# A change to a kernel

A Trainium2 kernel in raw Bass. Each change is traced through the code before it is run; then its result is given, and at the end why.

## The inputs

From the reference program:

~~~python
kernel_name = 'mk_seq_preln_d1_jaxref_r8_47c918'
_drawn_inputs = setup_inputs
def setup_inputs(seed: int=0):
    np.random.seed(seed)
    _w = jnp.asarray
    def _L0_attn_setup():
        import jax, jax.numpy as jnp
        import numpy as np
        import math
        N_HEADS = 16
        def rotate_half(x):
            x1 = x[..., :x.shape[-1] // 2]
            x2 = x[..., x.shape[-1] // 2:]
            return jnp.concatenate([-x2, x1], axis=-1)
        key = jax.random.key(seed)
        ks = jax.random.split(key, 3)
        B, S, D = (2, 256, 256)
        x = jax.random.normal(ks[0], (B, S, D), dtype=jnp.float32)
        w_qkv = jax.random.normal(ks[1], (D, 3 * D), dtype=jnp.float32) * (1.0 / math.sqrt(D))
        b_qkv = jnp.zeros((3 * D,), dtype=jnp.float32)
        w_o = jax.random.normal(ks[2], (D, D), dtype=jnp.float32) * (1.0 / math.sqrt(D))
        b_o = jnp.zeros((D,), dtype=jnp.float32)
        return {'x': x, 'w_qkv': w_qkv, 'b_qkv': b_qkv, 'w_o': w_o, 'b_o': b_o}
    _L0_attn_in = _L0_attn_setup()
    def _L0_ffn_setup():
        import jax, jax.numpy as jnp
        import numpy as np
        B, S, D_IN, D_OUT = (4, 256, 256, 256)
        EPS = 1e-10
        key = jax.random.key(seed)
        kx, kw, kb = jax.random.split(key, 3)
        x = jax.random.normal(kx, (B, S, D_IN), dtype=jnp.float32)
        weight = jax.random.normal(kw, (D_OUT, D_IN), dtype=jnp.float32) * 0.02
        bias = jax.random.normal(kb, (D_OUT,), dtype=jnp.float32) * 0.02
        return {'x': x, 'weight': weight, 'bias': bias}
    _L0_ffn_in = _L0_ffn_setup()
    _d = {'L0_attn_x': _L0_attn_in['x'], 'L0_attn_w_qkv': _L0_attn_in['w_qkv'], 'L0_attn_b_qkv': _L0_attn_in['b_qkv'], 'L0_attn_w_o': _L0_attn_in['w_o'], 'L0_attn_b_o': _L0_attn_in['b_o'], 'L0_ffn_weight': _L0_ffn_in['weight'], 'L0_ffn_bias': _L0_ffn_in['bias']}
    _x0 = _d['L0_attn_x']
    _d['L0_attn_x'] = jax.random.normal(jax.random.fold_in(jax.random.key(seed), 1), (8, 256, 256), dtype=_x0.dtype)
    del _x0
    return _d
def setup_inputs(seed=0):
    import zlib
    import numpy as np
    out = dict(_drawn_inputs(seed))
    spreads = {'L0_attn_b_qkv': (0.0, 0.1), 'L0_attn_b_o': (0.0, 0.1)}
    factors = {'L0_ffn_bias': 2.938}
    for name, (base, spread) in spreads.items():
        noise = np.random.default_rng([zlib.crc32(name.encode()), seed]).standard_normal(out[name].shape)
        drawn = base * np.exp(spread * noise) if base else spread * noise
        out[name] = jnp.asarray(drawn.astype(out[name].dtype))
    for name, factor in factors.items():
        out[name] = (out[name] * factor).astype(out[name].dtype)
    return out
~~~

## The kernel

This version passes the check below. Parts that the changes do not touch are left out, as marked.

~~~python
from contextlib import ExitStack
import numpy as np
import concourse.bass as bass
from concourse import mybir
F32 = mybir.dt.float32
F32R = mybir.dt.float32r
BF16 = mybir.dt.bfloat16
ALU = mybir.AluOpType
ACT = mybir.ActivationFunctionType
AX = mybir.AxisListType
P = 128
B, S, D = 8, 256, 256
H, HD = 16, 16
T = S // P
C = D // P
HALF = HD // 2
# ... lines 17 to 23 stand in the diff
THIRDS = 3
SESSIONS = 2 * THIRDS
SLOTS = 3
EPS = 1e-5
TERNARY_EPS = 1e-10
MASKED = -9e15
WEIGHT_SCALE = (HD ** -0.5, 1.0, 1.0)
C_ID = 0
C_COS, C_SIN = C_ID + P, C_ID + P + S
C_Q = C_SIN + S
C_K = C_Q + S
C_MASK = C_K + S
C_SHIFT = C_MASK + ROWS
C_END = C_SHIFT + 2 * P - ROWS
def do(n, step, *args):
    if 0 <= n < B:
        step(n, *args)
# ... lines 41 to 45 left out
def wait(eng, sem, value):
    if value > 0:
        eng.wait_ge(sem, value)
def spread(ap, axis, n):
    ap = ap.unsqueeze(axis)
    shape = list(ap.shape)
    shape[axis] = n
    return ap.to_broadcast(shape)
def layer_kernel(nc, x, w_qkv, b_qk, b_v, w_o, b_o, w_f, b_f, consts, out):
    ctx = ExitStack()
    with ctx:
        def sb(name, shape, dt=F32):
            return ctx.enter_context(nc.sbuf_tensor(name, shape, dt))
        def sem(name):
            return ctx.enter_context(nc.semaphore(name))
        const = sb("const", [P, C_END])
        cos_tab = const[:, C_COS:C_SIN]
        sin_tab = const[:, C_SIN:C_Q]
        ident = const[:, C_ID:C_COS]
        shift_bf = sb("shift_bf", [P, 2 * P - ROWS], BF16)
        mask_bf = sb("mask_bf", [P, Q, ROWS], BF16)
# ... lines 67 to 83 left out
        zeros_bf = sb("zeros_bf", [P, 512], BF16)
        linear_bias = sb("linear_bias", [P, 2, D])
        attn_bias = sb("attn_bias", [P, D])
        xs = sb("xs", [P, B, T, D])
        stats = sb("stats", [P, T, 6])
        mean_var = sb("mean_var", [P, T, 2])
        rstd = sb("rstd", [P, 4, T])
        minus_half = sb("minus_half", [P, T])
        xn = sb("xn", [P, T, D])
        xn_h = sb("xn_h", [P, C, S], F32R)
        xn_l = sb("xn_l", [P, C, S], F32R)
# ... lines 95 to 105 stand in the diff
        attn = sb("attn", [P, T, H, HD])
        attn_h = sb("attn_h", [P, C, S], F32R)
        attn_l = sb("attn_l", [P, C, S], F32R)
        x_bias = sb("x_bias", [P, T, D])
        x2 = sb("x2", [P, T, D])
        x2_bias = sb("x2_bias", [P, T, D])
        stats2 = sb("stats2", [P, T, 6])
        mean_var2 = sb("mean_var2", [P, T, 2])
        rstd2 = sb("rstd2", [P, 4, T])
        xn2 = sb("xn2", [P, T, D])
        xn2_h = sb("xn2_h", [P, C, S], F32R)
        xn2_l = sb("xn2_l", [P, C, S], F32R)
# ... lines 118 to 122 left out
        scoret_ps = two_banks("scoret_ps")
        def score_banks(a, m):
            return scoret_ps if a == 0 and m % 2 else score_ps
        def scoret_banks(b, m):
            return score_ps if b == B - 1 and m % 2 else scoret_ps
# ... lines 128 to 131 left out
        ident_in, tables_in, rows_const_in, masks_in, bias_in, wo_in, wf_in, linear_bias_in = (
            sem(n) for n in ("ident_in", "tables_in", "rows_const_in", "masks_in", "bias_in", "wo_in", "wf_in", "linear_bias_in"))
        wqkv_in, rows_filled = sem("wqkv_in"), sem("rows_filled")
        x_in = [sem(f"x_in{n}") for n in range(B)]
        zeros_made, ones_made, half_made, v_ones_made = (
            sem(n) for n in ("zeros_made", "ones_made", "half_made", "v_ones_made"))
        masks_made, wh_made, wl_made = sem("masks_made"), sem("wh_made"), sem("wl_made")
        bias_cols_made, attn_bias_ps, attn_bias_made = (
            sem(n) for n in ("bias_cols_made", "attn_bias_ps", "attn_bias_made"))
        wf_step, wf_sum_ps, wf_ready = sem("wf_step"), sem("wf_sum_ps"), sem("wf_ready")
        stats_step, var_made = sem("stats_step"), sem("var_made")
        rstd_step, rstd_made = sem("rstd_step"), sem("rstd_made")
# ... lines 144 to 154 stand in the diff
        o_made = [sem(f"o_made{i}") for i in range(2)]
        ot_ps, rsum_made, attn_made = sem("ot_ps"), sem("rsum_made"), sem("attn_made")
        attnt_ps, attnh_made, attnl_made = sem("attnt_ps"), sem("attnh_made"), sem("attnl_made")
        woh_made, wol_made = sem("woh_made"), sem("wol_made")
        x_bias_made, x2_bias_made = sem("x_bias_made"), sem("x2_bias_made")
        proj_ps, x2_made = sem("proj_ps"), sem("x2_made")
        stats2_step, var2_made = sem("stats2_step"), sem("var2_made")
        rstd2_step, rstd2_made = sem("rstd2_step"), sem("rstd2_made")
        xn2_made, xn2t_ps = sem("xn2_made"), sem("xn2t_ps")
        xn2h_made, xn2l_made = sem("xn2h_made"), sem("xn2l_made")
        ffn_ps, y_made, y_out = sem("ffn_ps"), sem("y_made"), sem("y_out")
        TURNS = B + 3
        def score_third(m):
# ... lines 168 to 174 stand in the diff
            return (a0_ps, a1_ps)[part] if c == B - 1 else c_ps
        def tokens(c, part):
            ts = tiles(c, part)
            return slice(ts.start * P, ts.stop * P)
        def channels_first(c, part):
            n = len(tiles(c, part)) * P
            return part_bank(c, part)[:, 0:C * n].rearrange("p (c s) -> p c s", c=C)
        def tokens_first(c, part):
            n = len(tiles(c, part))
            return part_bank(c, part)[:, 0:n * D].rearrange("p (t d) -> p t d", t=n)
        GROUP_SESSIONS = (2, 3, 5, 6)
# ... lines 186 to 188 left out
        def _(sp):
            sp.dma_start(xs[:, 0], x[0].rearrange("(t p) d -> p t d", p=P)).then_inc(x_in[0], 16)
            sp.dma_start(ident, consts[:, C_ID:C_COS]).then_inc(ident_in, 16)
            sp.dma_start(const[:, C_COS:C_Q], consts[:, C_COS:C_Q]).then_inc(tables_in, 16)
            sp.dma_start(bias_in_qk[:], b_qk).then_inc(bias_in, 16)
            sp.dma_start(xs[:, 1], x[1].rearrange("(t p) d -> p t d", p=P)).then_inc(x_in[1], 16)
            sp.dma_start(const[:, C_Q:C_MASK], consts[:, C_Q:C_MASK]).then_inc(rows_const_in, 16)
            sp.dma_start(const[:, C_MASK:C_END], consts[:, C_MASK:C_END]).then_inc(masks_in, 16)
            sp.dma_start(wf[:], w_f.rearrange("(c p) n -> p c n", p=P)).then_inc(wf_in, 16)
            sp.dma_start(wo[:], w_o.rearrange("(c p) n -> p c n", p=P)).then_inc(wo_in, 16)
            sp.dma_start(bias_v[:], b_v).then_inc(bias_in, 16)
            for i, b in enumerate((b_o, b_f)):
                sp.dma_start(linear_bias[:, i, :],
# ... lines 202 to 217 stand in the diff
                sp.dma_start(out[c].rearrange("(t p) d -> p t d", p=P)[:, ts.start:ts.stop],
                             xs[:, c, ts.start:ts.stop]).then_inc(y_out, 16)
# ... lines 220 to 227 stand in the diff
        @block.gpsimd
        def _(pool):
            nc.gpsimd.memset(zeros_bf[:], 0.0).then_inc(zeros_made, 1)
            nc.gpsimd.memset(minus_half[:], -0.5).then_inc(half_made, 1)
            def inverse_deviation(dst, mv, step_sem, made_sem, n, ts):
                ts = slice(ts.start, ts.stop)
                nc.gpsimd.tensor_scalar(dst[:, 0, ts], mv[:, ts, 1], 1.0, EPS, ALU.mult, ALU.add).then_inc(step_sem, 1)
                nc.gpsimd.tensor_scalar(dst[:, 3, ts], mv[:, ts, 0], -1.0, None, ALU.mult).then_inc(step_sem, 1)
                wait(pool, step_sem, 3 * n + 1)
                nc.gpsimd.tensor_tensor(dst[:, 1, ts], dst[:, 0, ts], minus_half[:, ts], ALU.pow).then_inc(step_sem, 1)
                wait(pool, step_sem, 3 * n + 3)
                nc.gpsimd.tensor_tensor(dst[:, 2, ts], dst[:, 3, ts], dst[:, 1, ts], ALU.mult).then_inc(made_sem, 1)
            def deviation(z):
                wait(pool, var_made, z + 1)
                wait(pool, xn_made, z)
                if z == 0:
                    wait(pool, half_made, 1)
                inverse_deviation(rstd, mean_var, rstd_step, rstd_made, z, range(T))
            def deviation2(c, part):
                wait(pool, var2_made, c + part + 1)
                wait(pool, xn2_made, c)
                inverse_deviation(rstd2, mean_var2, rstd2_step, rstd2_made, c + part, tiles(c, part))
            def fill_constants():
                nc.gpsimd.memset(ones[:], 1.0).then_inc(ones_made, 1)
                for i in range(SLOTS):
# ... lines 253 to 261 stand in the diff
                blk = probs[m // THIRDS][:, m % THIRDS].rearrange("p g (h q) -> p (g h) q", h=len(heads))[:, :, 0:P]
                nc.gpsimd.affine_select(out=blk, in_=blk, compare_op=ALU.is_ge, fill=0.0, base=0,
                                        pattern=[[0, blk.shape[1]], [1, P]],
                                        channel_multiplier=-1).then_inc(causal_done, 1)
            def add_bias(c):
                if c == 0:
                    wait(pool, attn_bias_made, 1)
                wait(pool, x2_made, c)
                nc.gpsimd.tensor_tensor(x_bias[:], xs[:, c], spread(attn_bias[:], 1, T), ALU.add).then_inc(x_bias_made, 1)
            def add_bias2(c, part):
# ... lines 272 to 276 left out
                nc.gpsimd.tensor_tensor(x2_bias[:, ts.start:ts.stop], x2[:, ts.start:ts.stop],
                                        spread(linear_bias[:, 1], 1, len(ts)), ALU.add).then_inc(x2_bias_made, 1)
            for turn in range(TURNS):
                z, a, b, c = turn, turn - 1, turn - 2, turn - 3
                do(z, deviation)
                once(turn == 0, fill_constants)
                do(c, deviation2, 0)
                once(c == B - 1, deviation2, c, 1)
                do(b, causal, 0)
                do(c, add_bias2, 0)
# ... lines 287 to 293 stand in the diff
                do(b, causal, 5)
        @block.scalar
        def _(act):
            for c in range(C):
                act.dma_start(wqkv[:, c, :], w_qkv[c * P:(c + 1) * P, :]).then_inc(wqkv_in, 16)
            def high_weights(i):
                if i == 0:
                    act.wait_ge(wqkv_in, 32)
                cols = slice(i * D, (i + 1) * D)
# ... lines 303 to 310 stand in the diff
                                                scale=rs[:, 1, t:t + 1])
                last.then_inc(made, 1)
            def first_normalise(z):
                wait(act, rstd_made, z + 1)
                wait(act, xnt_ps, z)
                normalise(xn, xs[:, z], rstd, xn_made, range(T))
            def xn_high(z):
                wait(act, xnt_ps, z + 1)
                wait(act, v_ps, z)
                nc.scalar.copy(xn_h[:].rearrange("p c s -> p (c s)"), a0_ps[:]).then_inc(xnh_made, 1)
            def v_copy(z):
                wait(act, v_ps, z + 1)
# ... lines 323 to 333 stand in the diff
                wait(act, scoret_done, SESSIONS * b + m + 1)
                nc.scalar.activation(probs[m // THIRDS][:, m % THIRDS], scoret_banks(b, m)[:], ACT.Exp).then_inc(exp_done, 1)
            def o_copy(c, octet):
                wait(act, pv_done, G * c + 2 * octet + 2)
                nc.scalar.copy(o_t[c % 2][:, octet, :], pv_ps[:]).then_inc(o_made[octet], 1)
            def high_output_weights():
                act.wait_ge(wo_in, 16)
                nc.scalar.copy(wo_h[:], wo[:]).then_inc(woh_made, 1)
            def attn_high(c, part):
                wait(act, attnt_ps, c + part + 1)
                nc.scalar.copy(attn_h[:, :, tokens(c, part)], channels_first(c, part)).then_inc(attnh_made, 1)
            def second_normalise(c, part):
                wait(act, rstd2_made, c + part + 1)
                normalise(xn2, x2, rstd2, xn2_made, tiles(c, part))
            def xn2_high(c, part):
                wait(act, xn2t_ps, c + part + 1)
                nc.scalar.copy(xn2_h[:, :, tokens(c, part)], channels_first(c, part)).then_inc(xn2h_made, 1)
            for turn in range(TURNS):
                z, a, b, c = turn, turn - 1, turn - 2, turn - 3
# ... lines 353 to 359 stand in the diff
                once(turn < SLOTS, fill_rows, turn)
                once(turn == 1, high_output_weights)
                do(b, exps, 0)
                do(c, attn_high, 0)
                once(c == B - 1, attn_high, c, 1)
# ... lines 365 to 373 stand in the diff
                do(b, o_copy, 0)
                do(b, exps, 5)
        @block.vector
        def _(dve):
            def low_weights(i):
                dve.wait_ge(wh_made, i + 1)
                cols = slice(i * D, (i + 1) * D)
                nc.vector.scalar_tensor_tensor(w_l[:, :, cols], wqkv[:, :, cols], WEIGHT_SCALE[i],
                                               w_h[:, :, cols].bitcast(F32), ALU.mult, ALU.subtract).then_inc(wl_made, 1)
            def masks():
                dve.wait_ge(masks_in, 16)
                nc.vector.tensor_copy(shift_bf[:], const[:, C_SHIFT:C_END]).then_inc(masks_made, 1)
                nc.vector.tensor_copy(mask_bf[:], spread(const[:, C_MASK:C_SHIFT], 1, Q)).then_inc(masks_made, 1)
# ... lines 387 to 391 left out
            def bias_columns():
                dve.wait_ge(bias_in, 32)
                nc.vector.tensor_copy(bias_v_cols[:], spread(bias_v[:], 2, P)).then_inc(bias_cols_made, 1)
            def add_attn_bias():
                dve.wait_ge(attn_bias_ps, 1)
                dve.wait_ge(linear_bias_in, 32)
                nc.vector.tensor_tensor(attn_bias[:], c_ps[:, 0:D], linear_bias[:, 0], ALU.add).then_inc(attn_bias_made, 1)
            def ternary_sum():
                dve.wait_ge(wf_in, 16)
                nc.vector.tensor_reduce(wf_abs[:, 0:1], wf[:], AX.XY, ALU.add,
                                        apply_absolute_value=True).then_inc(wf_step, 1)
            def ternary_weights():
# ... lines 404 to 406 left out
                nc.vector.tensor_scalar(wf_scale[:, 1:2], wf_scale[:, 0:1], TERNARY_EPS, 0.5, ALU.add, ALU.mult)
                nc.vector.tensor_scalar(wf_scale[:, 2:3], wf_scale[:, 0:1], TERNARY_EPS, -0.5, ALU.add,
# ... lines 409 to 413 left out
                nc.vector.tensor_tensor(wf_t[:], wf_up[:], wf_down[:], ALU.subtract).then_inc(wf_ready, 1)
            def statistics(n, st, mv, src, step, made, ts):
                for t in ts:
                    nc.vector.bn_stats(st[:, t], src[:, t]).then_inc(step, 1)
                for t in ts:
                    wait(dve, step, T * n + t + 1)
                    last = nc.vector.bn_aggr(mv[:, t], st[:, t])
                last.then_inc(made, 1)
            def low_output_weights():
                dve.wait_ge(woh_made, 1)
                nc.vector.tensor_tensor(wo_l[:], wo[:], wo_h[:].bitcast(F32), ALU.subtract).then_inc(wol_made, 1)
            def first_statistics(z):
                wait(dve, x_in[z], 16)
                wait(dve, rstd_made, z)
                statistics(z, stats, mean_var, xs[:, z], stats_step, var_made, range(T))
            def xn_low(z):
                wait(dve, xnh_made, z + 1)
                nc.vector.tensor_tensor(xn_l[:].rearrange("p c s -> p (c s)"), a0_ps[:],
                                        xn_h[:].bitcast(F32).rearrange("p c s -> p (c s)"),
# ... lines 433 to 439 stand in the diff
                src = (a1_ps, a0_ps)[j]
                half = [src[:, e * S:(e + 1) * S] for e in range(2)]
                offset = [bias_qk[:, 2 * j + e:2 * j + e + 1] for e in range(2)]
                for e in range(2):
                    nc.vector.scalar_tensor_tensor(rope_c[:, j, e], half[e], offset[e], cos_tab, ALU.add, ALU.mult)
                for e in range(2):
# ... lines 446 to 456 stand in the diff
                wait(dve, maxt_ps, a)
                nc.vector.tensor_reduce(neg_max[:, t, first:first + 2, heads.start:heads.stop],
                                        score_banks(a, m)[:].rearrange("p g (h k) -> p g h k", k=keys),
                                        AX.X, ALU.max, negate=True).then_inc(max_done, 1)
            def normalise_attention(c, t):
                wait(dve, ot_ps, T * c + t + 1)
                wait(dve, attnt_ps, c)
                heads = ot_banks[t][:].rearrange("p (h n) -> p h n", h=H)
                nc.vector.reciprocal(rsum[:, t], heads[:, :, HD]).then_inc(rsum_made, 1)
                wait(dve, rsum_made, T * c + t + 1)
                nc.vector.tensor_tensor(attn[:, t], heads[:, :, 0:HD], spread(rsum[:, t], 2, HD),
                                        ALU.mult).then_inc(attn_made, 1)
            def attn_low(c, part):
                wait(dve, attnh_made, c + part + 1)
                nc.vector.tensor_tensor(attn_l[:, :, tokens(c, part)], channels_first(c, part),
                                        attn_h[:, :, tokens(c, part)].bitcast(F32), ALU.subtract).then_inc(attnl_made, 1)
            def residual(c, part):
# ... lines 474 to 477 left out
                ts = slice(tiles(c, part).start, tiles(c, part).stop)
                nc.vector.tensor_tensor(x2[:, ts], tokens_first(c, part), x_bias[:, ts], ALU.add).then_inc(x2_made, 1)
# ... lines 480 to 483 left out
            def xn2_low(c, part):
                wait(dve, xn2h_made, c + part + 1)
                wait(dve, ffn_ps, c)
                nc.vector.tensor_tensor(xn2_l[:, :, tokens(c, part)], channels_first(c, part),
                                        xn2_h[:, :, tokens(c, part)].bitcast(F32), ALU.subtract).then_inc(xn2l_made, 1)
            def output(c, part):
                wait(dve, ffn_ps, c + part + 1)
                wait(dve, x2_bias_made, c + part + 1)
                ts = slice(tiles(c, part).start, tiles(c, part).stop)
                nc.vector.scalar_tensor_tensor(xs[:, c, ts], tokens_first(c, part), wf_scale[:, 0:1], x2_bias[:, ts],
                                               ALU.mult, ALU.add).then_inc(y_made, 1)
            for turn in range(TURNS):
                z, a, b, c = turn, turn - 1, turn - 2, turn - 3
                do(z, first_statistics)
                once(turn == 0, low_weights, 0)
                once(turn == 0, low_weights, 1)
                do(c, normalise_attention, 0)
                do(c, normalise_attention, 1)
                do(z, xn_low)
# ... lines 503 to 508 stand in the diff
                do(c, attn_low, 0)
                once(c == B - 1, attn_low, c, 1)
                do(c, residual, 0)
                once(c == B - 1, residual, c, 1)
# ... lines 513 to 524 stand in the diff
                once(turn == 0, bias_columns)
                once(turn == 0, ternary_sum)
                once(turn == 1, low_output_weights)
                once(turn == 1, add_attn_bias)
                once(turn == 1, ternary_weights)
        @block.tensor
        def _(pe):
            mm = nc.tensor.matmul
            def transposed(dst, src, sig):
                for c in range(C):
                    for t in range(T):
                        last = nc.tensor.transpose(dst[:, c * S + t * P:c * S + (t + 1) * P],
                                                   src[:, t, c * P:(c + 1) * P], ident)
                last.then_inc(sig, 1)
            def keep_warm(n):
                for _ in range(n):
                    mm(c_ps[:], zeros_bf[:, 0:P], zeros_bf[:], start=True, stop=True)
# ... lines 542 to 544 left out
            def ternary_scale():
                pe.wait_ge(wf_step, 1)
                pe.wait_ge(ones_made, 1)
                mm(c_ps[:, D:D + 1], ones[:], wf_abs[:, 0:1], start=True, stop=True).then_inc(wf_sum_ps, 1)
            def value_bias():
                pe.wait_ge(bias_cols_made, 1)
                pe.wait_ge(wo_in, 16)
                for c in range(C):
                    last = mm(c_ps[:, 0:D], bias_v_cols[:, c, :], wo[:, c, :], start=c == 0, stop=c == C - 1)
                last.then_inc(attn_bias_ps, 1)
            def xn_transpose(z):
# ... lines 556 to 558 left out
                wait(pe, rope_mul, 2 * z)
                transposed(a0_ps, xn, xnt_ps)
            def qk_project(z, j):
# ... lines 562 to 566 left out
                for e in range(2):
                    cols = slice((2 * j + e) * P, (2 * j + e + 1) * P)
                    dst = (a1_ps, a0_ps)[j][:, e * S:(e + 1) * S]
                    for c in range(C):
                        mm(dst, w_h[:, c, cols], xn_h[:, c, :], start=c == 0, stop=False)
                        mm(dst, w_l[:, c, cols], xn_h[:, c, :], start=False, stop=False)
                        last = mm(dst, w_h[:, c, cols], xn_l[:, c, :], start=False, stop=c == C - 1)
                last.then_inc(qk_ps, 1)
            def v_project(z):
                wait(pe, rope_mul, 2 * z + 1)
                if z == 0:
                    wait(pe, wl_made, 3)
                cols = slice(2 * D, 3 * D)
                for t in range(T):
                    dst, toks = a1_ps[:, t * D:(t + 1) * D], slice(t * P, (t + 1) * P)
                    for c in range(C):
                        mm(dst, xn_h[:, c, toks], w_h[:, c, cols], start=c == 0, stop=False)
                        mm(dst, xn_h[:, c, toks], w_l[:, c, cols], start=False, stop=False)
                        last = mm(dst, xn_l[:, c, toks], w_h[:, c, cols], start=False, stop=c == C - 1)
# ... lines 586 to 615 stand in the diff
                    for gg in range(2):
                        step(n, m, gg, i)
# ... lines 618 to 651 stand in the diff
                for t in range(T):
                    last = nc.tensor.transpose(scoret_ps[0:H, 0, t * P:(t + 1) * P],
                                               neg_max[:, t].rearrange("p g u -> p (g u)"), ident)
                last.then_inc(maxt_ps, 1)
            def values(b, g):
                wait(pe, causal_done, SESSIONS * b + GROUP_SESSIONS[g])
                wait(pe, v_made, b + 1)
                if b == 0 and g == 0:
                    pe.wait_ge(v_ones_made, SLOTS)
                if g == 0:
                    wait(pe, attn_made, T * b)
                if g == 2:
                    wait(pe, o_made[0], b + 1)
                pr, e = probs[g // 2], g % 2
                base = (g % 2) * S
                for t in range(T):
# ... lines 668 to 676 stand in the diff
            def o_transpose(c):
                wait(pe, o_made[0], c + 1)
                wait(pe, o_made[1], c + 1)
                wait(pe, y_made, c)
                if c == 0:
                    pe.wait_ge(attn_bias_made, 1)
                    pe.wait_ge(wf_ready, 1)
                for t in range(T):
                    for g in range(G):
                        last = nc.tensor.transpose(
                            ot_banks[t][:, g * P:(g + 1) * P],
                            o_t[c % 2][:, g // 2, (g % 2) * S + t * P:(g % 2) * S + (t + 1) * P], ident)
                    last.then_inc(ot_ps, 1)
            def part_transposed(c, part, src, sig):
                ts = tiles(c, part)
                for k in range(C):
                    for t in ts:
                        last = nc.tensor.transpose(channels_first(c, part)[:, k, (t - ts.start) * P:(t - ts.start + 1) * P],
                                                   src[:, t, k * P:(k + 1) * P], ident)
                last.then_inc(sig, 1)
# ... lines 697 to 699 left out
            def attn_project(c, part):
# ... lines 701 to 703 left out
                for t in tiles(c, part):
                    dst, toks = tokens_first(c, part)[:, t - tiles(c, part).start], slice(t * P, (t + 1) * P)
                    for k in range(C):
                        mm(dst, attn_h[:, k, toks], wo_h[:, k, :], start=k == 0, stop=False)
                        mm(dst, attn_h[:, k, toks], wo_l[:, k, :], start=False, stop=False)
                        last = mm(dst, attn_l[:, k, toks], wo_h[:, k, :], start=False, stop=k == C - 1)
                last.then_inc(proj_ps, 1)
# ... lines 711 to 713 left out
            def ternary_linear(c, part):
                wait(pe, xn2l_made, c + part + 1)
                for t in tiles(c, part):
                    dst, toks = tokens_first(c, part)[:, t - tiles(c, part).start], slice(t * P, (t + 1) * P)
                    for k in range(C):
                        mm(dst, xn2_h[:, k, toks], wf_t[:, k, :], start=k == 0, stop=False)
                        last = mm(dst, xn2_l[:, k, toks], wf_t[:, k, :], start=False, stop=k == C - 1)
                last.then_inc(ffn_ps, 1)
# ... lines 722 to 751 left out
def constants():
    inv_freq = (np.float32(1.0) / np.float32(10000.0) ** (np.arange(0, HD, 2, dtype=np.float32) / np.float32(HD)))
    freq = inv_freq.astype(np.float32)[:, None] * np.arange(S, dtype=np.float32)[None, :]
    freq = freq[np.arange(P) // Q % HALF]
    for_x, for_rotated = np.sin(freq), np.cos(freq)
    table = np.zeros((P, C_END), np.float32)
    table[:, C_COS:C_SIN] = for_x
    table[:, C_SIN:C_Q] = for_rotated
    table[:, C_ID:C_COS] = np.eye(P, dtype=np.float32)
    row = np.arange(P)[:, None] % ROWS
    table[:, C_MASK:C_SHIFT] = np.where(np.arange(ROWS)[None, :] > row, np.float32(MASKED), np.float32(0))
    table[:, C_SHIFT:C_END] = np.arange(2 * P - ROWS)[None, :] == row + P - ROWS
    at = np.arange(S)
    for g in range(4):
        for t in range(T):
            for strip in range(1, STRIPS):
# ... lines 768 to 774 stand in the diff
    for part in range(2):
        for half in range(2):
            for row in range(P):
                g, i, u = row // ROWS, row // Q % HALF, row % Q
                h = 8 * (g // 2) + 4 * (u // 2) + 2 * (g % 2) + u % 2
                order.append(h * 3 * HD + part * HD + half * HALF + i)
    order += [h * 3 * HD + 2 * HD + d for h in range(H) for d in range(HD)]
    return np.array(order)
def kernel(**inputs):
    import concourse.bacc as bacc
# ... lines 785 to 801 left out
    args.append(nc.dram_tensor("out_y", (B, S, D), F32, kind="ExternalOutput").ap())
# ... lines 803 to 805 left out
~~~

## The check

Each version is built for the chip and then run in the instruction-level simulator with its race detector on. The run must end, and the outputs must be finite and agree with the reference within bounds. A version can fail by a data race, a semaphore race, a deadlock, NaN or inf, wrong values, a read of memory that it has not written, or a refusal by the build. The simulator fills memory that was never written with NaN and refuses most reads of bytes that still belong to an earlier tile.

## Change 1, to the kernel above

~~~diff
--- before.py
+++ after.py
@@ -17,7 +17,8 @@
 ROWS = 32
 STRIPS = P // ROWS
 STEP = ROWS // HALF
-MAX_ROW = ROWS - 1
+MASK_ROWS = ROWS - 2
+MOVES = 12
 Q = H // 4
 G = H // 4
 VW = 32
@@ -95,11 +96,13 @@
         rope_c = sb("rope_c", [P, 2, 2, S])
         rope_s = sb("rope_s", [P, 2, 2, S])
         roped = sb("roped", [P, 2, 2, S])
-        q_t = [sb(f"q_t{i}", [P, Q, S]) for i in range(SLOTS)]
-        k_t = [sb(f"k_t{i}", [P, Q, S]) for i in range(SLOTS)]
+        rope_h = sb("rope_h", [P, 2, 2, S], F32R)
+        rope_l = sb("rope_l", [P, 2, 2, S], F32R)
+        rows = [sb(f"rows{i}", [P, 2, 2, Q, S], F32R) for i in range(SLOTS)]
         v = [sb(f"v{i}", [P, T, H, VW]) for i in range(SLOTS)]
         neg_max = sb("neg_max", [P, T, 4, Q])
-        max_t = sb("max_t", [H, S])
+        max_h = sb("max_h", [H, S], F32R)
+        max_l = sb("max_l", [H, S], F32R)
         probs = [sb(f"probs{i}", [P, THIRDS, 2, 512]) for i in range(2)]
         o_t = [sb(f"o_t{i}", [P, 2, 512]) for i in range(2)]
         rsum = sb("rsum", [P, T, H])
@@ -144,11 +147,11 @@
         xn_made, xnt_ps, xnh_made, xnl_made = (sem(n) for n in ("xn_made", "xnt_ps", "xnh_made", "xnl_made"))
         qk_ps, v_ps, v_made = sem("qk_ps"), sem("v_ps"), sem("v_made")
         rope_mul = sem("rope_mul")
-        rope_made = [sem(f"rope_made{j}") for j in range(2)]
+        rope_made, roped_h, roped_l = ([sem(f"{n}{j}") for j in range(2)] for n in ("rope_made", "roped_h", "roped_l"))
         qk_scaled = sem("qk_scaled")
         qk_in = [sem(f"qk_in{i}") for i in range(SLOTS)]
         score_done, max_done = sem("score_done"), sem("max_done")
-        maxt_ps, maxt_made = sem("maxt_ps"), sem("maxt_made")
+        maxt_ps, maxh_made, maxl_made = sem("maxt_ps"), sem("maxh_made"), sem("maxl_made")
         max_rows = [sem(f"max_rows{i}") for i in range(SLOTS)]
         scoret_done, exp_done, causal_done = sem("scoret_done"), sem("exp_done"), sem("causal_done")
         pv_done = sem("pv_done")
@@ -168,7 +171,7 @@
             first = 2 * (1 - m // THIRDS)
             return (first, 0, range(Q), P) if m % THIRDS == 0 else (first, 1, range(2 * (m % THIRDS) - 2, 2 * (m % THIRDS)), S)
         def scoret_third(m):
-            return 2 * (m // THIRDS), m % THIRDS % 2, (range(0, 2), range(Q), range(2, Q))[m % THIRDS]
+            return 2 * (m // THIRDS), int(m % THIRDS == 0), (range(Q), range(0, 2), range(2, Q))[m % THIRDS]
         def tiles(c, part):
             return range(part, part + 1) if c == B - 1 else range(T)
         def part_bank(c, part):
@@ -202,16 +205,26 @@
                              b.rearrange("(a n) -> a n", a=1).to_broadcast([P, D])).then_inc(linear_bias_in, 16)
             for n in range(2, B):
                 sp.dma_start(xs[:, n], x[n].rearrange("(t p) d -> p t d", p=P)).then_inc(x_in[n], 16)
-            def spread_rows(z, j):
+            def move_high(z, j):
                 if z < SLOTS:
-                    wait(sp, rows_filled, 2 * (z + 1))
+                    wait(sp, rows_filled, z + 1)
                 wait(sp, scoret_done, SESSIONS * (z - SLOTS + 1))
+                wait(sp, roped_h[j], z + 1)
                 for e in range(2):
-                    wait(sp, rope_made[j], 2 * z + e + 1)
-                    sp.dma_start((q_t, k_t)[j][z % SLOTS][e:P:STEP, :, :], roped[:, j, e, :]).then_inc(qk_in[z % SLOTS], 16)
+                    for product, place in (((0, e), (1, e)), ((0, e), (0, 2 + e)))[j]:
+                        sp.dma_start(rows[z % SLOTS][place:P:STEP, product, j].bitcast(F32),
+                                     rope_h[:, j, e, :].bitcast(F32)).then_inc(qk_in[z % SLOTS], 16)
+            def move_low(z, j):
+                wait(sp, roped_l[j], z + 1)
+                for e in range(2):
+                    product, place = ((0, 2 + e), (1, e))[j]
+                    sp.dma_start(rows[z % SLOTS][place:P:STEP, product, j].bitcast(F32),
+                                 rope_l[:, j, e, :].bitcast(F32)).then_inc(qk_in[z % SLOTS], 16)
             def move_maxima(b):
-                wait(sp, maxt_made, b + 1)
-                sp.dma_start(q_t[b % SLOTS][MAX_ROW:P:ROWS, :, :], max_t[:]).then_inc(max_rows[b % SLOTS], 16)
+                for i, (made, src) in enumerate(((maxh_made, max_h), (maxl_made, max_l))):
+                    wait(sp, made, b + 1)
+                    sp.dma_start(rows[b % SLOTS][MASK_ROWS + i:P:ROWS, 1, 0].bitcast(F32),
+                                 src[:].bitcast(F32)).then_inc(max_rows[b % SLOTS], 16)
             def store(c, part):
                 wait(sp, y_made, c + part + 1)
                 ts = tiles(c, part)
@@ -220,8 +233,10 @@
             for turn in range(TURNS):
                 z, a, b, c = turn, turn - 1, turn - 2, turn - 3
                 do(b, move_maxima)
-                do(z, spread_rows, 0)
-                do(z, spread_rows, 1)
+                do(z, move_high, 0)
+                do(z, move_high, 1)
+                do(z, move_low, 0)
+                do(z, move_low, 1)
                 do(c, store, 0)
                 once(c == B - 1, store, c, 1)
             sp.wait_ge(y_out, 16 * (B + 1))
@@ -253,9 +268,13 @@
                     nc.gpsimd.memset(v[i][:, :, :, HD:VW], 1.0).then_inc(v_ones_made, 1)
             def rope_sum(z, j):
                 wait(pool, rope_mul, 2 * z + j + 1)
-                wait(pool, qk_in[(z - 1) % SLOTS], 64 * ((z - 1) // SLOTS + 1) if z > 0 else 0)
-                nc.gpsimd.tensor_tensor(roped[:, j, 0], rope_c[:, j, 0], rope_s[:, j, 0], ALU.subtract).then_inc(rope_made[j], 1)
+                wait(pool, roped_l[j], z)
+                nc.gpsimd.tensor_tensor(roped[:, j, 0], rope_c[:, j, 0], rope_s[:, j, 0], ALU.subtract)
                 nc.gpsimd.tensor_tensor(roped[:, j, 1], rope_c[:, j, 1], rope_s[:, j, 1], ALU.add).then_inc(rope_made[j], 1)
+            def rope_low(z, j):
+                wait(pool, roped_h[j], z + 1)
+                wait(pool, qk_in[(z - 1) % SLOTS], 16 * MOVES * ((z - 1) // SLOTS + 1) if z > 0 else 0)
+                nc.gpsimd.tensor_tensor(rope_l[:, j], roped[:, j], rope_h[:, j].bitcast(F32), ALU.subtract).then_inc(roped_l[j], 1)
             def causal(b, m):
                 wait(pool, exp_done, SESSIONS * b + m + 1)
                 _, _, heads = scoret_third(m)
@@ -287,7 +306,9 @@
                 once(c == B - 1, add_bias2, c, 1)
                 do(b, causal, 1)
                 do(z, rope_sum, 0)
+                do(z, rope_low, 0)
                 do(b, causal, 2)
+                do(z, rope_sum, 1)
                 do(b, causal, 3)
                 do(b, add_bias)
                 do(b, causal, 4)
@@ -303,8 +324,9 @@
                 nc.scalar.activation(w_h[:, :, cols], wqkv[:, :, cols], ACT.Copy, scale=WEIGHT_SCALE[i]).then_inc(wh_made, 1)
             def fill_rows(i):
                 act.wait_ge(rows_const_in, 16)
-                for dst, at in ((q_t, C_Q), (k_t, C_K)):
-                    nc.scalar.copy(dst[i][:], spread(const[:, at:at + S], 1, Q)).then_inc(rows_filled, 1)
+                for j, at in enumerate((C_Q, C_K)):
+                    last = nc.scalar.copy(rows[i][:, 1, j], spread(const[:, at:at + S], 1, Q))
+                last.then_inc(rows_filled, 1)
             def normalise(dst, src, rs, made, ts):
                 for t in ts:
                     last = nc.scalar.activation(dst[:, t], src[:, t], ACT.Identity, bias=rs[:, 2, t:t + 1],
@@ -323,11 +345,15 @@
                 wait(act, pv_done, G * (z - SLOTS + 1))
                 nc.scalar.copy(v[z % SLOTS][:, :, :, 0:HD],
                                a1_ps[:].rearrange("p (t h d) -> p t h d", t=T, h=H)).then_inc(v_made, 1)
-            def max_t_copy(b):
+            def rope_high(z, j):
+                wait(act, rope_made[j], z + 1)
+                wait(act, qk_in[(z - 1) % SLOTS], 16 * MOVES * ((z - 1) // SLOTS + 1) if z > 0 else 0)
+                nc.scalar.copy(rope_h[:, j], roped[:, j]).then_inc(roped_h[j], 1)
+            def max_high(b):
                 wait(act, maxt_ps, b + 1)
                 if b > 0:
-                    wait(act, max_rows[(b - 1) % SLOTS], 16 * ((b - 1) // SLOTS + 1))
-                nc.scalar.copy(max_t[:], scoret_ps[0:H, 0, 0:S]).then_inc(maxt_made, 1)
+                    wait(act, max_rows[(b - 1) % SLOTS], 32 * ((b - 1) // SLOTS + 1))
+                nc.scalar.copy(max_h[:], scoret_ps[0:H, 0, 0:S]).then_inc(maxh_made, 1)
             def exps(b, m):
                 if m % THIRDS == 0:
                     wait(act, pv_done, G * (b - 1) + 2 * (m // THIRDS) + 2)
@@ -353,7 +379,7 @@
                 once(turn == 0, high_weights, 0)
                 do(z, first_normalise)
                 do(c, o_copy, 1)
-                do(b, max_t_copy)
+                do(b, max_high)
                 once(turn == 0, high_weights, 1)
                 do(z, xn_high)
                 once(turn == 0, high_weights, 2)
@@ -365,9 +391,11 @@
                 do(b, exps, 1)
                 do(z, v_copy)
                 do(b, exps, 2)
+                do(z, rope_high, 0)
                 do(c, second_normalise, 0)
                 once(c == B - 1, second_normalise, c, 1)
                 do(b, exps, 3)
+                do(z, rope_high, 1)
                 do(c, xn2_high, 0)
                 once(c == B - 1, xn2_high, c, 1)
                 do(b, exps, 4)
@@ -433,7 +461,7 @@
                                         ALU.subtract).then_inc(xnl_made, 1)
             def rope_products(z, j):
                 wait(dve, qk_ps, 2 * z + j + 1)
-                wait(dve, rope_made[j], 2 * z)
+                wait(dve, rope_made[j], z)
                 if z == 0:
                     wait(dve, qk_scaled, 2)
                     wait(dve, tables_in, 16)
@@ -446,11 +474,15 @@
                     last = nc.vector.scalar_tensor_tensor(rope_s[:, j, e], half[1 - e], offset[1 - e], sin_tab,
                                                           ALU.add, ALU.mult)
                 last.then_inc(rope_mul, 1)
-            def rope_sum(z, j):
-                wait(dve, rope_mul, 2 * z + j + 1)
-                wait(dve, qk_in[(z - 1) % SLOTS], 64 * ((z - 1) // SLOTS + 1) if z > 0 else 0)
-                nc.vector.tensor_tensor(roped[:, j, 0], rope_c[:, j, 0], rope_s[:, j, 0], ALU.subtract).then_inc(rope_made[j], 1)
-                nc.vector.tensor_tensor(roped[:, j, 1], rope_c[:, j, 1], rope_s[:, j, 1], ALU.add).then_inc(rope_made[j], 1)
+            def rope_low(z, j):
+                wait(dve, roped_h[j], z + 1)
+                wait(dve, qk_in[(z - 1) % SLOTS], 16 * MOVES * ((z - 1) // SLOTS + 1) if z > 0 else 0)
+                nc.vector.tensor_tensor(rope_l[:, j], roped[:, j], rope_h[:, j].bitcast(F32), ALU.subtract).then_inc(roped_l[j], 1)
+            def max_low(b):
+                wait(dve, maxh_made, b + 1)
+                if b > 0:
+                    wait(dve, max_rows[(b - 1) % SLOTS], 32 * ((b - 1) // SLOTS + 1))
+                nc.vector.tensor_tensor(max_l[:], scoret_ps[0:H, 0, 0:S], max_h[:].bitcast(F32), ALU.subtract).then_inc(maxl_made, 1)
             def maxima(a, m):
                 first, t, heads, keys = score_third(m)
                 wait(dve, score_done, SESSIONS * a + m + 1)
@@ -503,6 +535,7 @@
                 once(turn == 0, low_weights, 2)
                 once(turn == 0, scale_bias)
                 once(turn == 0, masks)
+                do(b, max_low)
                 do(a, maxima, 0)
                 do(z, rope_products, 0)
                 do(a, maxima, 1)
@@ -513,12 +546,12 @@
                 do(c, second_statistics, 0)
                 once(c == B - 1, second_statistics, c, 1)
                 do(z, rope_products, 1)
-                do(z, rope_sum, 1)
                 do(a, maxima, 2)
                 do(a, maxima, 3)
                 do(c, xn2_low, 0)
                 once(c == B - 1, xn2_low, c, 1)
                 do(a, maxima, 4)
+                do(z, rope_low, 1)
                 do(c, output, 0)
                 once(c == B - 1, output, c, 1)
                 do(a, maxima, 5)
@@ -586,30 +619,30 @@
                 last.then_inc(v_ps, 1)
             def mask(a, m, gg, strip):
                 first, _, heads, keys = score_third(m)
-                rows = slice(ROWS * (first + gg), ROWS * (first + gg + 1))
+                at = slice(ROWS * (first + gg), ROWS * (first + gg + 1))
                 cols = slice(keys - P + ROWS * strip, keys - P + ROWS * (strip + 1))
                 mm(score_banks(a, m)[:, gg].rearrange("p (h k) -> p h k", k=keys)[:, :, cols],
-                   shift_bf[rows, P - ROWS * (strip + 1):2 * P - ROWS * (strip + 1)], mask_bf[rows, 0:len(heads), :],
+                   shift_bf[at, P - ROWS * (strip + 1):2 * P - ROWS * (strip + 1)], mask_bf[at, 0:len(heads), :],
                    start=strip == 0, stop=False, skip_group_check=True, tile_position=(ROWS * (first + gg), 0))
             def score(a, m, gg, i):
                 first, t, heads, keys = score_third(m)
-                row = ROWS * (first + gg)
-                rows = slice(row, row + MAX_ROW)
-                u, last = heads[i], i == len(heads) - 1
-                made = mm(score_banks(a, m)[:, gg, i * keys:(i + 1) * keys], q_t[a % SLOTS][rows, u, t * P:(t + 1) * P],
-                          k_t[a % SLOTS][rows, u, 0:keys], start=False, stop=last, skip_group_check=True,
-                          tile_position=(row, 0))
+                row, product, u = ROWS * (first + gg), i % 2, heads[i // 2]
+                at = slice(row, row + (ROWS, MASK_ROWS)[product])
+                last = i == 2 * len(heads) - 1
+                q, k = (rows[a % SLOTS][at, product, j, u] for j in range(2))
+                made = mm(score_banks(a, m)[:, gg, i // 2 * keys:(i // 2 + 1) * keys], q[:, t * P:(t + 1) * P], k[:, 0:keys],
+                          start=False, stop=last, skip_group_check=True, tile_position=(row, 0))
                 if last and gg == 1:
                     made.then_inc(score_done, 1)
             def score_t(b, m, gg, i):
                 first, t, heads = scoret_third(m)
                 width = S - t * P
-                row = ROWS * (first + gg)
-                rows = slice(row, row + MAX_ROW + 1)
-                u = heads[i]
-                made = mm(scoret_banks(b, m)[:, gg, i * width:(i + 1) * width], k_t[b % SLOTS][rows, u, t * P:(t + 1) * P],
-                          q_t[b % SLOTS][rows, u, t * P:S], start=True, stop=True, tile_position=(row, 0))
-                if i == len(heads) - 1 and gg == 1:
+                row, product, u = ROWS * (first + gg), i % 2, heads[i // 2]
+                at = slice(row, row + ROWS)
+                q, k = (rows[b % SLOTS][at, product, j, u] for j in range(2))
+                made = mm(scoret_banks(b, m)[:, gg, i // 2 * width:(i // 2 + 1) * width], k[:, t * P:(t + 1) * P],
+                          q[:, t * P:S], start=product == 0, stop=product == 1, tile_position=(row, 0))
+                if i == 2 * len(heads) - 1 and gg == 1:
                     made.then_inc(scoret_done, 1)
             def both(n, step, m, i):
                 if 0 <= n < B:
@@ -618,34 +651,23 @@
             def session(a, b, m):
                 if 0 <= a < B:
                     if m == 0:
-                        wait(pe, qk_in[a % SLOTS], 64 * (a // SLOTS + 1))
+                        wait(pe, qk_in[a % SLOTS], 16 * MOVES * (a // SLOTS + 1))
                         if a == 0:
                             pe.wait_ge(masks_made, 2)
                     wait(pe, max_done, SESSIONS * a + m - (a == 0))
                 if 0 <= b < B:
                     if m == 0:
-                        wait(pe, max_rows[b % SLOTS], 16 * (b // SLOTS + 1))
+                        wait(pe, max_rows[b % SLOTS], 32 * (b // SLOTS + 1))
                     wait(pe, exp_done, SESSIONS * b + m - (b == B - 1 and m > 0))
                 both(a, mask, m, 0)
                 both(b, score_t, m, 0)
                 for strip in range(1, STRIPS):
                     both(a, mask, m, strip)
-                if m % THIRDS == 0:
-                    both(a, score, m, 0)
-                    both(a, score, m, 1)
-                    both(b, score_t, m, 1)
-                    both(a, score, m, 2)
-                    both(a, score, m, 3)
-                elif m % THIRDS == 1:
-                    both(b, score_t, m, 1)
-                    both(a, score, m, 0)
-                    both(b, score_t, m, 2)
-                    both(b, score_t, m, 3)
-                    both(a, score, m, 1)
-                else:
-                    both(a, score, m, 0)
-                    both(b, score_t, m, 1)
-                    both(a, score, m, 1)
+                products = 2 * len(scoret_third(m)[2])
+                for i in range(products):
+                    both(a, score, m, i)
+                    if i + 1 < products:
+                        both(b, score_t, m, i + 1)
             def maxima_transpose(b):
                 wait(pe, max_done, SESSIONS * (b + 1))
                 wait(pe, exp_done, SESSIONS * b)
@@ -668,9 +690,9 @@
                     for i in range(4):
                         gg, u = i // 2, i % 2
                         if t == 0:
-                            src = pr[:, 2 * e, gg, u * S:(u + 1) * S]
+                            src = pr[:, 1 + e, gg, u * S:(u + 1) * S]
                         else:
-                            src = pr[:, 1, gg, (2 * e + u) * P:(2 * e + u + 1) * P]
+                            src = pr[:, 0, gg, (2 * e + u) * P:(2 * e + u + 1) * P]
                         last = mm(pv_ps[VW * i:VW * (i + 1), base + t * P:base + S], v[b % SLOTS][:, t, 4 * g + i, :],
                                   src, start=t == 0, stop=t == 1)
                 last.then_inc(pv_done, 1)
@@ -768,7 +790,7 @@
                 to = ROWS * g + STEP * (t * (STRIPS - 1) + strip) + 2
                 table[to, C_Q:C_K] = (at // P == t) & (at % P < ROWS * strip)
                 table[to, C_K:C_MASK] = np.where((at // P == t) & (at % P // ROWS == strip), np.float32(MASKED), np.float32(0))
-        table[ROWS * g + MAX_ROW, C_K:C_MASK] = 1
+        table[ROWS * g + MASK_ROWS:ROWS * (g + 1), C_K:C_MASK] = 1
     return table
 def columns():
     order = []
~~~

### Trace

1. The hunks in order.
- Constants: `MASK_ROWS = 30` and `MOVES = 12` replace `MAX_ROW = 31`.
- Buffers: `q_t`/`k_t` become `rows[i]` `[P, 2, 2, Q, S]` F32R; `rope_h`, `rope_l`, `max_h`, `max_l` are new.
- Semaphores: `roped_h`, `roped_l`, `maxh_made` and `maxl_made` are new.
- `scoret_third`: the t=1 third moves to m%3==0.
- SP: `move_high`, `move_low`, and `move_maxima` with two DMAs.
- Pool: `rope_sum` for both j, plus `rope_low(z,0)`.
- ACT: `fill_rows` on product 1 only, `rope_high`, `max_high`.
- DVE: `rope_low(z,1)`, `max_low`, and the new `rope_made` count.
- PE: two products per head, a new session loop, new `probs` indices in `values`.
- Host table: ones on two rows per strip.

2. Space. `rows` is 2·2·4·256·4 = 16384 B, times 3 = 49152, against 24576 before. `rope_h` and `rope_l` add 8192 and the maxima add 1024. Growth is 33792 B. A total can only be estimated, since lines 67 to 83 are left out. The printed tiles come to about 168 KiB, and the weights, inferred from their uses, to about 33 KiB. That is roughly 198 KiB against the about 208 KiB usable that the Trainium skill gives for SBUF. The estimate leaves about 10 KiB.

3. Is every byte of `rows` written before PE reads it? `fill_rows` writes only `rows[i][:, 1, j]`. Product 0 must therefore come wholly from DMA.
- For j=0: high at places 0, 1 of product 0 (and product 1); low at `(0, 2 + e)`, places 2, 3.
- For j=1: high at `(0, e)` and `(0, 2 + e)`; low at `(1, e)`.

With `place:P:STEP` and STEP=4, places 0 to 3 cover all 128 partitions of product 0 for q and k. Each destination is 32·4·256 elements and each source 128·256, which agree. Coverage is complete.

4. Is the algebra right? Product 0 gives qh·kh + ql·kh. Product 1, places 0 and 1, gives qh·kl. The missing ql·kl is second order. In product 1, places 2 and 3 hold constants: `to` runs over 6, 10, ..., 26 in each strip, and rows 30, 31 have k = 1. `MASK_ROWS + i:P:ROWS` puts `max_h` and `max_l` on q rows 30, 31. `score` reads rows 0 to 29 of product 1, so it omits the maxima; `score_t` reads all 32. Rows 30 and 31 have places 2 and 3, which the product 1 moves never touch. Values agree.

5. Counts. `move_high` issues 4 DMAs for each j, 8 in all; `move_low` issues 2 for each j, 4 in all. That is 12 = `MOVES`. For z=0 `qk_in[0]` reaches 192; for z=3, 384; for z=6, 576. PE waits `16 * MOVES * (a // SLOTS + 1)`, the full total. The next user of slot 0 waits for `scoret_done` 6·(z-2), so for z=3 it needs 6, after batch 0. No later increment can complete an earlier count. `max_rows` gains 32 per batch and every wait uses 32. `rows_filled` gains 1 per slot, on the second of two ACT copies, and the wait is z+1. The Trainium skill calls the ACT queue strict FIFO, and the same engine issues both copies.

6. Reuse of the rope buffers. `rope_sum(z,j)` waits `roped_l[j]` ≥ z. That follows `rope_low(z-1,j)`, which itself waited `roped_h[j]`, so both readers of `roped` are finished. `rope_high(z,j)` waits all 12 moves of z-1; among them `move_low` waits `roped_l`, so `rope_h` has no remaining reader. `rope_low` waits the same 192. `rope_products` waits `rope_made[j]` ≥ z, matching one increment per batch where two existed before.

The first Pool addition has no increment. Each Q7 core takes instructions in turn, and the Trainium skill says completion needs all eight cores, so completion of the second addition covers the first. The Pool read of `roped` in `rope_low` crosses `roped_h`, an ACT semaphore reached after `rope_made`. Ordered.

7. PSUM groups. In `score_t`, i = 0, 1 are head 0's products with start True then False; i = 2 starts head 1. That start clears the bank's written bits but not head 0's data, and head 0 is already finished. In `score`, mask strip 0 clears the bits and later strips write their own columns. For keys=256, columns 0 to 127 have clear bits, so product 0 overwrites them and product 1 adds. gg=0 and gg=1 use separate banks, so the two row tiles do not share one. Closed.

8. Does the session loop issue everything? For m%3==0, both `score_third` and `scoret_third` name 4 heads: 8 products. Otherwise both name 2: 4 products. `score_t` 0 is issued first and the loop issues i+1 up to products-1. The signals at `2 * len(heads) - 1` with gg=1 occur once each.

9. Does `values` match the new thirds? Index 0 holds t=1, four heads of 128; index 1 holds heads 0, 1; index 2 holds heads 2, 3. `1 + e` and `0` with `(2 * e + u) * P` select these. `GROUP_SESSIONS` (2, 3, 5, 6) covers indices 0 and 1 for e=0 and all three for e=1. `causal` takes the first 128 columns of each head, correct for both widths.

10. The maxima. `max_high` (ACT) reads `scoret_ps` bank 0, then `max_low` waits `maxh_made`, so the two readers do not meet. PE's next `score_t` waits `max_rows` 32, which needs both DMAs and so `max_low`. For b=0, a=1; the a==0 use of `scoret_ps` is already finished by `max_done`. No bank conflict.

11. Deadlock, middle turn.
- Pool does `deviation2(c)`, causal 0 and 1, `rope_sum(z,0)`, then blocks in `rope_low(z,0)` until ACT passes exps 0 to 2. exps 2 needs session 2, hence maxima 1 on DVE, which precedes `second_statistics`. Of the causal calls, `values(b,0)` needs only causal 0 and 1.
- Causal 2 then runs, and `rope_sum(z,1)` needs `rope_products(z,1)`, before maxima 2.
- ACT's `rope_high(z,1)` follows exps 3, which needs maxima 2.
- DVE's `rope_low(z,1)` follows maxima 4, later than all of these.

No cycle shows.

12. One new edge: session 0 now waits `max_low`, which stands after `normalise_attention(c)` and `xn_low(z)` on DVE. PE must therefore issue `o_transpose(c)` and `xn_transpose(z)` before session 0. The PE turn order is left out. The printed code already required both before session 1, since maxima 0 follows `xn_low`. Their place relative to session 0 stays open.

13. Operand legality. `max_low` takes one PSUM input. Pool touches only SBUF. The DMAs bitcast both ends to F32, so nothing casts on the SP queue. The moved bytes were rounded in `rope_h`, `rope_l`, `max_h` and `max_l`. The Trainium skill does not say whether a builder objects to DMA as the last writer of an F32R operand. No printed line shows a refusal.

14. Weighing. No certain fault was found. The riskiest new access is PE's read of product 0, which nothing fills except the moves; the full wait `16 * MOVES * (a // SLOTS + 1)` closes it. What remains is the unseen PE order of step 12 (deadlock), then a builder rule on F32R. The forecast is a pass.

Verdict before the run: it passes the check (chance of passing: 75 in 100).

### Result

The version passed the check.

## Why change 1 passed

A near version deadlocked:

~~~text
DeadlockException: Deadlock detected!
simulate(): machine quiescent with 41 timeline(s) still parked — deadlock:
  core 0 I-1124: parked on SemWait { wait: SyncWait { sync_type: semaphore, id: 146, ant_name: Some("roped_h1"), wait_mode: sem_ge_imm, wait_value: Some(3), wait_reg: None }, receive_overhead_ns: 11 }
  core 0 I-112: parked on SemWait { wait: SyncWait { sync_type: semaphore, id: 145, ant_name: Some("roped_h0"), wait_mode: sem_ge_imm, wait_value: Some(3), wait_reg: None }, receive_overhead_ns: 0 }
[cut]
~~~

From that version to this one:

~~~diff
--- before.py
+++ after.py
@@ -387,5 +387,4 @@
                 once(turn == 1, high_output_weights)
                 do(b, exps, 0)
-                do(z, rope_high, 0)
                 do(c, attn_high, 0)
                 once(c == B - 1, attn_high, c, 1)
@@ -393,8 +392,9 @@
                 do(z, v_copy)
                 do(b, exps, 2)
-                do(z, rope_high, 1)
+                do(z, rope_high, 0)
                 do(c, second_normalise, 0)
                 once(c == B - 1, second_normalise, c, 1)
                 do(b, exps, 3)
+                do(z, rope_high, 1)
                 do(c, xn2_high, 0)
                 once(c == B - 1, xn2_high, c, 1)
@@ -547,5 +547,4 @@
                 once(c == B - 1, second_statistics, c, 1)
                 do(z, rope_products, 1)
-                do(z, rope_low, 1)
                 do(a, maxima, 2)
                 do(a, maxima, 3)
@@ -553,4 +552,5 @@
                 once(c == B - 1, xn2_low, c, 1)
                 do(a, maxima, 4)
+                do(z, rope_low, 1)
                 do(c, output, 0)
                 once(c == B - 1, output, c, 1)
~~~

The narrowest point is the wait of `rope_high(z, 0)` for `rope_made[0]`. Pool issues `rope_sum(z, 0)` only after `do(b, causal, 1)`, and `causal(b, 1)` waits for `exp_done` from `exps(b, 1)`. ACT must therefore issue exps 1 before `rope_high(z, 0)`. The passing version puts `do(z, rope_high, 0)` after `do(b, exps, 2)`, so the chain runs one way.

The near version put it after `do(b, exps, 0)`. At turn 2 (z=2, b=0), ACT waits for Pool's `rope_sum(2, 0)`, Pool waits in `causal(0, 1)` for exps 1, and exps 1 stands behind ACT's wait. In turns 0 and 1 b is negative, so `causal` is skipped; turn 2 is the first that can close the loop.

The message fits: `roped_h0` at 3 is z + 1 for z=2, parked most likely in SP's `move_high(2, 0)`; `roped_h1` at 3 is likely DVE's `rope_low(2, 1)`. Both are victims. The ACT and Pool waits that form the cycle are not in the uncut part, so that pair rests on the code.

The deciding rule comes from the code: each engine's program order, joined by these waits, must have no cycle.

The trace in hindsight. The forecast was right. Step 11 decided it: it put `rope_sum(z,0)` after causal 1 and let Pool block until ACT had passed exps 0 to 2. It did not spell out that causal 1 needs exps 1.

Step 2 is false in "The printed tiles come to about 168 KiB": the printed SBUF tiles sum to 168,584 B, about 164.6 KiB.

Step 2 also guessed the unprinted weights; the build settles that the tiles fit. Step 12 left the PE order open because its lines are left out, and step 13 left the F32R question open. The pass settles that no deadlock arises and that this build accepts the operands; it settles nothing further about the chip.

To carry over. When work is split over in-order engines by semaphores, list for each new wait what stands before its producer on the producer's engine, and check that none of it needs a later instruction of the waiting engine. Test the first turn in which all pipeline stages involved are active, here turn 2.
